# A change to a kernel

A Trainium2 kernel in raw Bass. Each change is traced through the code before it is run; then its result is given, and at the end why.

## The inputs

From the reference program:

~~~python
kernel_name = 'mk_conv_seq_d2_conv_nhwc192_r4_908793'
~~~

The reference program's inputs, by name, type and shape:

~~~text
x: float32 [32, 56, 56, 48]
L0_conv_W1: float32 [16, 48]
L0_conv_b1: float32 [16]
L0_conv_W2: float32 [16, 16]
L0_conv_b2: float32 [16]
L0_conv_mask_token: float32 [8, 16]
L0_conv_Wh: float32 [2304, 16]
L0_conv_bh: float32 [2304]
L0_conv_Wd: float32 [16, 48]
L0_conv_bd: float32 [16]
L0_conv_Wu: float32 [48, 16]
L0_conv_bu: float32 [48]
L1_conv_ln1_g: float32 [48]
L1_conv_ln1_b: float32 [48]
L1_conv_w_qkv: float32 [48, 144]
L1_conv_b_qkv: float32 [144]
L1_conv_bias_table: float32 [169, 6]
L1_conv_w_proj: float32 [48, 48]
L1_conv_b_proj: float32 [48]
L1_conv_ln2_g: float32 [48]
L1_conv_ln2_b: float32 [48]
L1_conv_w_ffn1: float32 [3, 3, 48, 192]
L1_conv_bn1_scale: float32 [192]
L1_conv_bn1_shift: float32 [192]
L1_conv_w_ffn2: float32 [1, 1, 192, 48]
L1_conv_bn2_scale: float32 [48]
L1_conv_bn2_shift: float32 [48]
~~~

## The kernel

This version passes the check below. Parts that the changes do not touch are left out, as marked.

~~~python
from contextlib import ExitStack
import numpy as np
import concourse.bass as bass
from concourse import mybir
F32 = mybir.dt.float32
F32R = mybir.dt.float32r
ALU = mybir.AluOpType
ACT = mybir.ActivationFunctionType
AX = mybir.AxisListType
B, H, W, C = 32, 56, 56, 48
D, M = 16, 8
WS, SHIFT, HEADS = 7, 3, 6
HD = C // HEADS
HID = 4 * C
N = WS * WS
NWC = W // WS
HW = H * W
SCALE = 0.17677669529663687
EPS = 1e-3
TAPS = 9
GI = 128 // D
# ... lines 22 to 25 left out
T1 = R1 * W
C1 = H // R1
FIRST = 2
STORES = 5
BO = 64
PP = BO + C
# ... lines 32 to 38 stand in the diff
TY = WS * YW
XP = W + SHIFT
class Pack:
    def __init__(self, shapes):
        self.place, self.width = {}, 0
        for name, (rows, cols) in shapes.items():
            self.place[name] = (rows, self.width, cols)
            self.width += cols
    def at(self, tile, name):
        rows, start, cols = self.place[name]
# ... lines 49 to 51 left out
        for name, (rows, start, cols) in self.place.items():
# ... lines 53 to 60 left out
})
PACK2 = Pack({
    "wq": (PP, PP), "wk": (PP, PP), "wv": (PP, 2 * C), "wvd": (PP, PP), "wp": (PP, PP),
# ... lines 64 to 71 stand in the diff
    "s1": (HID // 2, 2), "t1": (HID // 2, 2), "s2": (C, 1), "t2": (C, 1),
})
def layer0(nc, x, pack, x1s):
    ctx = ExitStack()
    with ctx:
        def sb(name, shape, dtype=F32):
            return ctx.enter_context(nc.sbuf_tensor(name, shape, dtype))
        def sem(name):
            return ctx.enter_context(nc.semaphore(name))
# ... lines 81 to 93 left out
        part = sb("part", [128, C1])
# ... lines 95 to 103 left out
        ps = [ctx.enter_context(nc.psum_tensor(f"pa{i}", [128, 512], F32)) for i in range(8)]
# ... lines 105 to 113 left out
        lmax_done, nmax_done, exp_done, rsum_done, msel_done = (
# ... lines 115 to 119 left out
        def w(name):
            return PACK1.at(cw, name)
# ... lines 122 to 125 left out
        block = ctx.enter_context(nc.Block())
        @block.sync
        def _(sp):
# ... lines 129 to 133 left out
            def store(k, g):
                wrap = SHIFT * W
                for start, end, chunks in ((0, 3, 3), (3, 5, 5), (5, RC - 1, C1)):
                    sp.wait_ge(x1_done, (g * C1 + chunks) * PAIRS + 1)
                    for p in range(PAIRS):
                        pair = g * PAIRS + p
                        sp.dma_start(x1s[start:end, pair, :, :].rearrange("n c t -> c n t"),
                                     xt[k][:, p, wrap + start * T2:wrap + end * T2].rearrange(
                                         "c (n t) -> c n t", n=end - start)).then_inc(x_out[k], 16)
                        if start == 0:
                            sp.dma_start(x1s[RC - 1, pair, :, T2 - wrap:T2], xt[k][:, p, 0:wrap]).then_inc(x_out[k], 16)
                        if end == RC - 1:
                            sp.dma_start(x1s[RC - 1, pair, :, 0:T2 - wrap], xt[k][:, p, wrap + end * T2:HW]).then_inc(x_out[k], 16)
# ... lines 147 to 172 left out
        def _(pe):
            pe.wait_ge(weights_in, 16)
            pe.wait_ge(wu_set, 1)
            with pe.Fori(0, GROUPS // 2) as gg:
                for k in range(2):
                    g = gg * 2 + k
                    pe.wait_ge(x_in[k], gg * (PAIRS * 16) + PAIRS * 16)
                    for c in range(C1 + 2):
                        if c == FIRST:
                            pe.wait_ge(x_rest_in[k], gg * (PAIRS * 16) + PAIRS * 16)
                        if c < C1:
                            if c == 1:
                                pe.wait_ge(x1_done, g * (C1 * PAIRS) + 1)
                            for p in range(PAIRS):
                                if c >= 2 and p % 2 == 0:
                                    pe.wait_ge(relu_done, (g * C1 + c - 2) * 2 + p // 2 + 1)
                                mm = pe.matmul(ps[2 * (c % 2) + p // 2][64 * (p % 2):64 * (p % 2) + 64, 0:T1],
# ... lines 190 to 242 left out
        def _(act):
            act.wait_ge(weights_in, 16)
            act.wait_ge(pad_zero, 1)
            with act.Fori(0, GROUPS // 2) as gg:
                for k in range(2):
                    g = gg * 2 + k
                    for c in range(C1 + 1):
                        if c < C1:
                            if c >= 2:
                                act.wait_ge(down_split, g * C1 + c - 1)
                            for q in range(2):
                                act.wait_ge(in_mm, (g * C1 + c) * 2 + q + 1)
                                for i in range(2):
                                    rows = slice(64 * q + 32 * i, 64 * q + 32 * i + 32)
                                    ins = act.activation(mid[rows, c % 2, :], ps[2 * (c % 2) + q][64 * i + 32:64 * i + 64, 0:T1],
# ... lines 258 to 262 left out
                        if c >= 1:
                            act.wait_ge(w2_done, g * C1 + c)
                            act.activation(feat[:, cols(c - 1)], ps[4 + (c - 1) % 2][:, 0:T1], ACT.Identity,
                                           bias=w("b2")).then_inc(feat_done, 1)
# ... lines 267 to 277 left out
        def _(dve):
# ... lines 279 to 283 left out
            with dve.Fori(0, GROUPS // 2) as gg:
                for k in range(2):
                    g = gg * 2 + k
                    for c in range(C1 + 2):
                        if c < C1:
                            if c >= 2:
                                dve.wait_ge(w2_done, g * C1 + c - 1)
                            for q in range(2):
                                dve.wait_ge(down_done, (g * C1 + c) * 2 + q + 1)
                                for i in range(2):
                                    rows = slice(64 * q + 32 * i, 64 * q + 32 * i + 32)
                                    ins = dve.tensor_scalar(hidden[rows, c % 2, :], ps[2 * (c % 2) + q][64 * i:64 * i + 32, 0:T1],
# ... lines 296 to 310 left out
                    for c in range(C1):
# ... lines 312 to 314 left out
                        dve.tensor_tensor_reduce(out=hidden[:, c % 2, :], in0=ps[6 + c % 2][:, 0:T1], in1=feat[:, cols(c)],
                                                 scale=1.0, scalar=0.0, op0=ALU.mult, op1=ALU.add,
# ... lines 317 to 332 left out
                    for i in range(GI):
                        ins = dve.tensor_scalar(cwt_hi[:, :, i, :], cw_hi[:, :, :], image[:, i:i + 1], None, op0=ALU.mult)
                    ins.then_inc(cwt_hi_set, 1)
                    dve.wait_ge(cw_lo_set, g + 1)
                    for i in range(GI):
                        ins = dve.tensor_scalar(cwt_lo[:, :, i, :], cw_lo[:, :, :], image[:, i:i + 1], None, op0=ALU.mult)
# ... lines 339 to 345 left out
def attention(nc, x1s, pack, x2s, ys):
    ctx = ExitStack()
    with ctx:
        def sb(name, shape, dtype=F32):
            return ctx.enter_context(nc.sbuf_tensor(name, shape, dtype))
        def sem(name):
            return ctx.enter_context(nc.semaphore(name))
        cw = sb("cw2", [128, PACK2.width])
        wqs, wks, wvs = sb("wqs", [PP, PP]), sb("wks", [PP, PP]), sb("wvs", [PP, 2 * C])
        bqs, bks, bvs, bps = sb("bqs", [PP, 1]), sb("bks", [PP, 1]), sb("bvs", [PP, 1]), sb("bps", [PP, 1])
        bias = sb("bias", [2 * N, 2, 2, HN])
        xin = [sb(f"xin{a}", [PP, WS, XP]) for a in range(2)]
        xres = [sb(f"xres{a}", [PP, WS, W]) for a in range(2)]
        xc = sb("xc", [PP, T2])
        sum_r = sb("sum_r", [PP, PP], F32R)
        sq = sb("sq", [PP, T2])
        sq_hi, sq_lo = sb("sq_hi", [PP, T2], F32R), sb("sq_lo", [PP, T2], F32R)
        sq2_hi, sq2_lo = sb("sq2_hi", [PP, T2], F32R), sb("sq2_lo", [PP, T2], F32R)
        lnv = sb("lnv", [PP, T2])
        rstd = sb("rstd", [PP, T2])
        h = sb("h", [PP, NWC, 2, N])
# ... lines 367 to 380 stand in the diff
        ps_s = [ctx.enter_context(nc.psum_tensor(f"ps_s{i}", [128, 512], F32)) for i in range(3)]
        ps_t = ctx.enter_context(nc.psum_tensor("ps_t", [128, 2, 512], F32))
# ... lines 383 to 388 stand in the diff
        sq_split, sq2_split = sem("sq_split"), sem("sq2_split")
# ... lines 390 to 408 stand in the diff
        def each_chunk(body):
            split = (RC - 1) * pairs // 2
            last = CHUNKS // 2 - 1
# ... lines 412 to 417 left out
            body(CHUNKS - 2, last, 0, 1)
            body(CHUNKS - 1, last, 1, 1)
        def at_edges(n):
# ... lines 421 to 426 stand in the diff
        @block.sync
        def _(sp):
            sp.dma_start(cw[:, :], pack).then_inc(weights_in, 16)
            def load(n, a):
                for i in range(2):
                    sp.dma_start(xin[a][BO * i:BO * i + C, :, 0:W],
                                 x1s[n, C * i:C * i + C, :].rearrange("c (r n) -> c r n", r=WS)).then_inc(x_in[a], 16)
            def store(n, a):
                sp.wait_ge(x2_set, n + 1)
                sp.wait_ge(y_set, n + 1)
                for i in range(2):
                    sp.dma_start(x2s[n, C * i:C * i + C, :].rearrange("c (r n) -> c r n", r=WS),
                                 xo[a][BO * i:BO * i + C, :, :]).then_inc(x2_out[a], 16)
# ... lines 440 to 458 stand in the diff
                sp.wait_ge(y_out[a], CHUNKS // 2 * 32)
        @block.gpsimd
        def _(pool):
            for a in range(2):
                ins = pool.memset(xin[a][:, :, :], 0.0)
# ... lines 464 to 479 stand in the diff
                pool.tensor_tensor(sq_lo[:, :], sq[:, :], sq_hi[:, :], ALU.subtract).then_inc(sq_split, 1)
# ... lines 481 to 492 stand in the diff
                    pool.wait_ge(s_mm, n * NWC - NWC)
                for win in range(NWC):
# ... lines 495 to 506 stand in the diff
                    pool.wait_ge(y_out[a], m * 32)
                pool.tensor_tensor(y[a][:, :, 1:1 + W], xc2[:, :].rearrange("c (r n) -> c r n", r=WS),
                                   rstd2[:, :].rearrange("c (r n) -> c r n", r=WS), ALU.mult).then_inc(ymul_done, 1)
            def body(n, m, a, low):
                before2, before, after, after2 = at_edges(n)
                if after:
# ... lines 513 to 534 stand in the diff
        def _(pe):
            pe.wait_ge(weights_in, 16)
            for i, name in enumerate(("wq", "wk", "wvd")):
                mm = pe.matmul(ps_m[0][0:PP, i:i + 1], w(name), w("be1"), start=True, stop=True)
            mm.then_inc(bias_mm, 1)
            pe.wait_ge(biases, 3)
            pe.matmul(ps_m[0][0:PP, 3:4], w("wp"), bvs[:, :], start=True, stop=True).then_inc(bp_mm, 1)
            pe.wait_ge(pad_set, 1)
            pe.wait_ge(folded, 3)
            def scores(n, d, a):
# ... lines 545 to 547 left out
                for win in (2 * d, 2 * d + 1):
                    if win >= 3:
                        pe.wait_ge(s_biased, n * NWC + win - 2)
                    elif at_edges(n)[1]:
                        pe.wait_ge(s_biased, n * NWC + (-1, 0, -2)[win])
                    pe.matmul(ps_s[win % 3][0:2 * N, 0:HN], qbd[a][:, win, :],
                              kex[a][:, win, :, :].rearrange("c h k -> c (h k)"), start=True, stop=True).then_inc(s_mm, 1)
            def transposes(n, d):
                t = n * DUOS + d
                pe.wait_ge(exp_done, t + 1)
                if not isinstance(n, int) or t >= 1:
                    pe.wait_ge(pt_set, t)
                for i in range(2):
                    for j in range(HEADS // 2):
# ... lines 562 to 581 stand in the diff
                pe.matmul(ps_m[bank][0:PP, 0:T2], sum_r[:, :], hi[:, :], start=True, stop=False)
                pe.matmul(ps_m[bank][0:PP, 0:T2], sum_r[:, :], lo[:, :], start=False, stop=True).then_inc(signal, 1)
            def center(n, a):
                pe.wait_ge(wrapped, n + 1)
                misc(0, w("center"), xin[a][:, :, SHIFT:XP], center_mm)
# ... lines 587 to 592 left out
            def keys(n):
                misc(0, wks[:, :], h[:, :, 0, :], k_mm)
            def value_rows(n, half):
                if half == 0:
                    pe.wait_ge(h_twice, n + 1)
                    pe.wait_ge(q_set, n * 2 + 2)
                else:
                    pe.wait_ge(k_set, n + 1)
                for i in range(4):
                    win = 4 * half + i
# ... lines 603 to 614 stand in the diff
            def variance2(n):
                pe.wait_ge(sq2_split, n + 1)
                sum_squares(1, sq2_hi, sq2_lo, var2_mm)
# ... lines 618 to 625 stand in the diff
                if before:
                    transposes(n - 1, 3)
                if before2:
# ... lines 629 to 666 stand in the diff
            pe.wait_ge(ln_done, 1)
            keys(0)
            pe.wait_ge(vones_set, 1)
            value_rows(0, 0)
            value_rows(0, 1)
# ... lines 672 to 685 stand in the diff
        @block.scalar
        def _(act):
            act.preload_act_table_set("natural_log_exp_and_others")
            def wrap(n, m, a):
                act.wait_ge(x_in[a], m * 32 + 32)
                act.activation(xin[a][:, :, W:XP], xin[a][:, :, 0:SHIFT], ACT.Copy).then_inc(wrapped, 1)
            def centered(n):
# ... lines 693 to 699 stand in the diff
                act.activation(sq_hi[:, :], ps_m[0][0:PP, 0:T2], ACT.Square).then_inc(squared, 1)
            def ln(n):
                act.wait_ge(var_mm, n + 1)
                act.activation(lnv[:, :], ps_m[0][0:PP, 0:T2], ACT.Ln, bias=w("eps"), scale=1 / C).then_inc(ln_done, 1)
            def rsqrt(n):
                act.wait_ge(ln_done, n + 1)
                act.activation(rstd[:, :], lnv[:, :], ACT.Exp, scale=-0.5).then_inc(rstd_done, 1)
            def queries(n, a):
                act.wait_ge(q_mm, n + 1)
                if at_edges(n)[0]:
                    act.wait_ge(s_mm, n * NWC - NWC)
                for i in range(2):
                    rows = slice(BO * i, BO * i + C)
                    act.activation(qbd[a][rows, :, i * N:(i + 1) * N], ps_m[1][rows, 0:T2].rearrange("c (w k) -> c w k", w=NWC),
                                   ACT.Identity, bias=bqs[rows, :]).then_inc(q_set, 1)
            def keys(n):
                act.wait_ge(k_mm, n + 1)
                if at_edges(n)[1]:
# ... lines 718 to 747 stand in the diff
                if at_edges(n)[1]:
                    act.wait_ge(ymul_done, n)
                act.activation(xc2[:, :], ps_m[1][0:PP, 0:T2], ACT.Copy).then_inc(xc2_copied, 1)
                act.activation(sq2[:, :], ps_m[1][0:PP, 0:T2], ACT.Square)
                act.activation(sq2_hi[:, :], ps_m[1][0:PP, 0:T2], ACT.Square).then_inc(squared2, 1)
            def ln2(n):
                act.wait_ge(var2_mm, n + 1)
                act.activation(lnv2[:, :], ps_m[1][0:PP, 0:T2], ACT.Ln, bias=w("eps"), scale=1 / C).then_inc(ln2_done, 1)
            def rsqrt2(n):
                act.wait_ge(ln2_done, n + 1)
# ... lines 758 to 763 stand in the diff
                    transposed(n - 1, 2)
                    exps(n - 1, 3)
                if after:
                    centered(n + 1)
                if before:
                    transposed(n - 1, 3)
                if after:
                    squares()
# ... lines 772 to 779 stand in the diff
                if after:
                    rsqrt(n + 1)
                if before2:
                    ln2(n - 2)
                exps(n, 1)
                if before2:
# ... lines 786 to 802 stand in the diff
            centered(0)
            squares()
            ln(0)
# ... lines 806 to 810 left out
            n = CHUNKS - 1
            transposed(n, 2)
            exps(n, 3)
            centered2(n - 1)
# ... lines 815 to 830 stand in the diff
            dve.tensor_scalar(wks[:, :], w("wk"), w("g1"), None, op0=ALU.mult).then_inc(folded, 1)
            dve.tensor_scalar(wvs[:, :], w("wv"), w("g1"), None, op0=ALU.mult).then_inc(folded, 1)
            masked = w("masked").rearrange("q (s k) -> q s k", s=4)
            for s in range(4):
                dve.tensor_tensor(bias[:, s // 2, s % 2, :].rearrange("q (h k) -> q h k", h=HEADS),
                                  w("rel").rearrange("q (h k) -> q h k", h=HEADS),
                                  masked[:, s, :].unsqueeze(1).to_broadcast([2 * N, HEADS, N]), ALU.add).then_inc(tables, 1)
            dve.wait_ge(bias_mm, 1)
            dve.tensor_scalar(bqs[:, :], ps_m[0][0:PP, 0:1], w("bq"), SCALE, op0=ALU.add, op1=ALU.mult).then_inc(biases, 1)
            dve.tensor_scalar(bks[:, :], ps_m[0][0:PP, 1:2], w("bk"), None, op0=ALU.add).then_inc(biases, 1)
            dve.tensor_scalar(bvs[:, :], ps_m[0][0:PP, 2:3], w("bv"), None, op0=ALU.add).then_inc(biases, 1)
            dve.wait_ge(bp_mm, 1)
# ... lines 843 to 849 stand in the diff
                i = d % 2
                for k in range(2):
                    win = 2 * d + k
                    dve.wait_ge(s_mm, n * NWC + win + 1)
                    if k == 0 and (not isinstance(n, int) or t >= 2):
                        dve.wait_ge(t_mm, t - 1)
                    dve.tensor_tensor(s_sb[i][:, k, :], ps_s[win % 3][0:2 * N, 0:HN],
                                      bias[:, low, int(win == NWC - 1), :], ALU.add).then_inc(s_biased, 1)
# ... lines 858 to 867 stand in the diff
            def normalize(n):
                dve.wait_ge(rstd_done, n + 1)
                if at_edges(n)[1]:
# ... lines 871 to 938 stand in the diff
        def sb(name, shape, dtype=F32):
            return ctx.enter_context(nc.sbuf_tensor(name, shape, dtype))
        def sem(name):
            return ctx.enter_context(nc.semaphore(name))
        half = HID // 2
# ... lines 944 to 959 left out
        ps_f = [ctx.enter_context(nc.psum_tensor(f"ps_f{i}", [128, 512], F32)) for i in range(2)]
# ... lines 961 to 970 left out
        def w(name):
            return PACK3.at(cw, name)
        def by_column(tile):
            return tile[:, :].rearrange("q (k m) -> q k m", k=3)
        block = ctx.enter_context(nc.Block())
        @block.sync
        def _(sp):
            sp.dma_start(cw[:, :], pack).then_inc(weights_in, 16)
            def load_rows(pair, a, tile, first, channels, shift, move, signal):
# ... lines 980 to 982 left out
                to = (SHIFT + 1 - shift) * YW - move
# ... lines 984 to 991 left out
                to = (skip + 1 - shift) * YW
# ... lines 993 to 1032 left out
        def _(pool):
            for row in (0, H - 1):
                ins = pool.memset(ya[:, row * YW:(row + 1) * YW], 0.0)
# ... lines 1036 to 1044 left out
        def _(pe):
            def convolve(bank, a, c, k):
                rows = slice(c * R1, (c + 1) * R1)
# ... lines 1048 to 1170 left out
def program(nc, x, pack1, pack2, pack3, out):
    scratch = (RC, B // 2, 2 * C, T2)
    x1s = nc.dram_tensor("x1_chunks", scratch, F32, kind="Internal").ap()
# ... lines 1174 to 1180 left out
def packed_layer0(W1, b1, W2, b2, mask_token, Wh, bh, Wd, bd, Wu, bu):
# ... lines 1182 to 1199 left out
    return PACK1.filled({
        "w1d": w1d, "w2": w2, "mt": mt, "wh": wh, "bh": bht, "wu": wu,
        "b1": np.tile(b1, GI), "b2": np.tile(b2, GI), "bd": np.tile(bd, GI), "bu": np.tile(bu, 2),
# ... lines 1203 to 1205 left out
def both(v):
    out = np.zeros((PP,) + v.shape[1:], np.float32)
    out[0:C] = v
    out[BO:PP] = v
    return out
# ... lines 1211 to 1215 left out
def packed_attention(ln1_g, ln1_b, w_qkv, b_qkv, bias_table, w_proj, b_proj, ln2_g, ln2_b):
    r, c = (v.reshape(-1) for v in np.meshgrid(np.arange(WS), np.arange(WS), indexing="ij"))
    place = (r[:, None] - r[None, :] + WS - 1) * (2 * WS - 1) + (c[:, None] - c[None, :] + WS - 1)
    rel = bias_table[place].transpose(0, 2, 1)
    cut = WS - SHIFT
    row_cut = (r[:, None] < cut) != (r[None, :] < cut)
    col_cut = (c[:, None] < cut) != (c[None, :] < cut)
    none = np.zeros((N, N), bool)
    masked = np.stack([none, col_cut, row_cut, row_cut | col_cut], 1) * np.float32(-100.0)
    wv = np.zeros((PP, 2 * C), np.float32)
# ... lines 1226 to 1239 stand in the diff
        "wvd": diagonal(w_qkv[:, third[2]]), "wp": diagonal(w_proj),
        "g1": both(ln1_g), "be1": both(ln1_b), "bq": both(b_qkv[third[0]]), "bk": both(b_qkv[third[1]]),
# ... lines 1242 to 1249 stand in the diff
    half = HID // 2
    taps = w_ffn1.transpose(1, 0, 2, 3)
    wa = taps.reshape(3, 3 * C, HID)[:, 0:128].transpose(1, 0, 2)
    wb = both(taps[:, 2, rest:].reshape(C, HID))
    wf2 = w_ffn2.reshape(2, half, C).transpose(1, 0, 2)
    return PACK3.filled({
        "wa": wa, "wb": wb, "wf2": wf2, "s1": bn1_scale.reshape(2, half).T, "t1": bn1_shift.reshape(2, half).T,
# ... lines 1257 to 1278 left out
~~~

## The check

Each version is built for the chip and then run in the instruction-level simulator with its race detector on. The run must end, and the outputs must be finite and agree with the reference within bounds. A version can fail by a data race, a semaphore race, a deadlock, NaN or inf, wrong values, a read of memory that it has not written, or a refusal by the build. The simulator fills memory that was never written with NaN and refuses most reads of bytes that still belong to an earlier tile.

## Change 1, to the kernel above

~~~diff
--- before.py
+++ after.py
@@ -32,7 +32,8 @@
 T2 = WS * W
 RC = H // WS
 CHUNKS = RC * B // 2
-OP = BO + C + HEADS
+QP = BO + N
+VW = 2 * HD + 2
 HN = HEADS * N
 DUOS = NWC // 2
 YW = W + 2
@@ -64,8 +65,7 @@
     "g1": (PP, 1), "be1": (PP, 1), "bq": (PP, 1), "bk": (PP, 1), "bv": (PP, 1), "bp": (PP, 1),
     "g2": (PP, 1), "be2": (PP, 1), "rel": (2 * N, HN), "masked": (2 * N, 4 * N),
     "center": (PP, PP), "sum": (PP, PP), "head": (PP, HEADS), "eps": (PP, 1),
-    "couple": (2 * N, 2), "vones": (2 * N, HEADS // 2 * HEADS), "den": (OP, PP),
-    "ident": (2 * N, 2 * N),
+    "couple": (2 * N, 2), "own": (2 * N, 2 * HD), "ident": (2 * N, 2 * N), "pick": (QP, 2 * N),
 })
 PACK3 = Pack({
     "wa": (128, 3 * HID), "wb": (PP, HID), "wf2": (HID // 2, 2 * C),
@@ -367,14 +367,13 @@
         ks = sb("ks", [PP, NWC, N])
         qbd = [sb(f"qbd{a}", [PP, NWC, 2 * N]) for a in range(2)]
         kex = [sb(f"kex{a}", [PP, NWC, HEADS, N]) for a in range(2)]
-        vex = [sb(f"vex{a}", [2 * N, NWC, HEADS // 2, 2 * BO]) for a in range(2)]
+        vs = [sb(f"vs{a}", [2 * N, NWC * 2 * (HEADS // 2), VW]) for a in range(2)]
         s_sb = [sb(f"s{i}", [2 * N, 2, HN]) for i in range(2)]
         mx = [sb(f"mx{i}", [2 * N, 2, HEADS]) for i in range(2)]
-        pt = [sb(f"pt{i}", [2 * N, 2 * HN + OP - 2 * N]) for i in range(2)]
-        osb = [sb(f"osb{a}", [OP, WS, W]) for a in range(2)]
-        lnd = sb("lnd", [PP, T2])
-        rden = sb("rden", [PP, T2])
-        odiv = sb("odiv", [PP, T2])
+        pt = [sb(f"pt{d}", [2 * N, 2, HEADS // 2, 2, N]) for d in range(DUOS)]
+        rden = [sb(f"rden{half}", [QP, 4 * HEADS]) for half in range(2)]
+        on = [sb(f"on{a}", [QP, NWC, C]) for a in range(2)]
+        ot = sb("ot", [PP, WS, W])
         xo = [sb(f"xo{a}", [PP, WS, W]) for a in range(2)]
         xc2, sq2, lnv2, rstd2 = sb("xc2", [PP, T2]), sb("sq2", [PP, T2]), sb("lnv2", [PP, T2]), sb("rstd2", [PP, T2])
         y = [sb(f"y{a}", [PP, WS, YW]) for a in range(2)]
@@ -383,6 +382,7 @@
         ps_o = ctx.enter_context(nc.psum_tensor("ps_o", [128, 512], F32))
         ps_m = [ctx.enter_context(nc.psum_tensor(f"ps_m{i}", [128, 512], F32)) for i in range(2)]
         weights_in, xin_zeroed, zeroed, vones_set = sem("at_weights_in"), sem("xin_zeroed"), sem("at_zeroed"), sem("vones_set")
+        o_rows_set = sem("o_rows_set")
         folded, bias_mm, biases, bp_mm, tables, pad_set = (
             sem("folded"), sem("bias_mm"), sem("biases"), sem("bp_mm"), sem("tables"), sem("pad_set"))
         sum_set = sem("sum_set")
@@ -390,19 +390,21 @@
         x_in = [sem(f"at_x_in{a}") for a in range(2)]
         x2_out = [sem(f"x2_out{a}") for a in range(2)]
         y_out = [sem(f"y_out{a}") for a in range(2)]
-        wrapped, xres_set = sem("wrapped"), sem("xres_set")
+        xres_in = [sem(f"xres_in{a}") for a in range(2)]
+        wrapped = sem("wrapped")
         center_mm, xc_copied, squared, var_mm, ln_done, rstd_done, h_done, h_twice = (
             sem("center_mm"), sem("xc_copied"), sem("squared"), sem("var_mm"), sem("ln_done"), sem("rstd_done"), sem("h_done"),
             sem("h_twice"))
         q_mm, q_set, k_mm, k_set, v_mm, v_set, kex_set = (
             sem("q_mm"), sem("q_set"), sem("k_mm"), sem("k_set"), sem("v_mm"), sem("v_set"), sem("kex_set"))
-        o_set, den_mm, lnd_done, rden_set, odiv_set, proj_mm, x2_set = (
-            sem("o_set"), sem("den_mm"), sem("lnd_done"), sem("rden_set"), sem("odiv_set"), sem("proj_mm"), sem("x2_set"))
+        rden_set, o_set, ot_mm, ot_set, proj_mm, x2_set = (
+            sem("rden_set"), sem("o_set"), sem("ot_mm"), sem("ot_set"), sem("proj_mm"), sem("x2_set"))
         center2_mm, xc2_copied, squared2, var2_mm, ln2_done, rstd2_done, ymul_done, y_set = (
             sem("center2_mm"), sem("xc2_copied"), sem("squared2"), sem("var2_mm"), sem("ln2_done"), sem("rstd2_done"),
             sem("ymul_done"), sem("y_set"))
-        s_mm, s_biased, max_done, shifted, exp_done, t_mm, pt_set, pv_mm = (
-            sem("s_mm"), sem("s_biased"), sem("max_done"), sem("shifted"), sem("exp_done"), sem("t_mm"), sem("pt_set"), sem("pv_mm"))
+        s_mm, s_biased, max_done, shifted, pool_shifted, exp_done, t_mm, pt_set, pv_mm = (
+            sem("s_mm"), sem("s_biased"), sem("max_done"), sem("shifted"), sem("pool_shifted"), sem("exp_done"), sem("t_mm"),
+            sem("pt_set"), sem("pv_mm"))
         def w(name):
             return PACK2.at(cw, name)
         pairs = B // 2
@@ -421,6 +423,8 @@
             if isinstance(n, int):
                 return n >= 2, n >= 1, n + 1 < CHUNKS, n + 2 < CHUNKS
             return True, True, True, True
+        def by_head(tile):
+            return tile[:, :, :].rearrange("q w (h k) -> q (w h) k", h=HEADS)
         def windows(ap):
             return ap.rearrange("c (r w k) -> c w r k", r=WS, w=NWC)
         block = ctx.enter_context(nc.Block())
@@ -440,19 +444,31 @@
                     sp.dma_start(ys[n, C * i:C * i + C, :].rearrange("c (r n) -> c r n", r=WS),
                                  y[a][BO * i:BO * i + C, :, :]).then_inc(y_out[a], 16)
             def load_ahead(n, a):
-                sp.wait_ge(xres_set, n + 1)
                 sp.wait_ge(center_mm, n + 1)
                 load(n + 2, a)
+            def load_residual(n, a):
+                if at_edges(n)[0]:
+                    sp.wait_ge(x2_set, n - 1)
+                for i in range(2):
+                    sp.dma_start(xres[a][BO * i:BO * i + C, :, :],
+                                 x1s[n, C * i:C * i + C, :].rearrange("c (r n) -> c r n", r=WS)).then_inc(xres_in[a], 16)
             sp.wait_ge(xin_zeroed, 1)
             load(0, 0)
             load(1, 1)
-            load_ahead(0, 0)
-            load_ahead(1, 1)
+            sp.wait_ge(zeroed, 1)
+            for n in range(2):
+                load_residual(n, n)
+            for n in range(2):
+                load_ahead(n, n)
             with sp.Fori(1, CHUNKS // 2 - 1) as m:
                 for a in range(2):
                     load_ahead(m * 2 + a, a)
+                    load_residual(m * 2 + a, a)
                     store(m * 2 + a - 2, a)
-            for n in range(CHUNKS - 4, CHUNKS):
+            for n in range(CHUNKS - 2, CHUNKS):
+                load_residual(n, n % 2)
+                store(n - 2, n % 2)
+            for n in range(CHUNKS - 2, CHUNKS):
                 store(n, n % 2)
             for a in range(2):
                 sp.wait_ge(x2_out[a], CHUNKS // 2 * 32)
@@ -464,16 +480,13 @@
             ins.then_inc(xin_zeroed, 1)
             for a in range(2):
                 pool.memset(qbd[a][:, :, :], 0.0)
-                pool.memset(y[a][:, :, :], 0.0)
-                ins = pool.memset(pt[a][:, 2 * HN:], 0.0)
+                pool.memset(xres[a][:, :, :], 0.0)
+                ins = pool.memset(y[a][:, :, :], 0.0)
             ins.then_inc(zeroed, 1)
-            pool.wait_ge(zeroed, 2)
             pool.wait_ge(weights_in, 16)
-            ones = w("vones").rearrange("q (j h) -> q j h", j=HEADS // 2)
             for a in range(2):
-                for win in range(NWC):
-                    for o in (C, BO + C):
-                        ins = pool.tensor_copy(vex[a][:, win, :, o:o + HEADS], ones)
+                ins = pool.tensor_copy(vs[a][:, :, 2 * HD:VW],
+                                       w("couple").unsqueeze(1).to_broadcast([2 * N, NWC * 2 * (HEADS // 2), 2]))
             ins.then_inc(vones_set, 1)
             def split_squares(n):
                 pool.wait_ge(squared, n + 1)
@@ -481,12 +494,17 @@
             def split_squares2(n):
                 pool.wait_ge(squared2, n + 1)
                 pool.tensor_tensor(sq2_lo[:, :], sq2[:, :], sq2_hi[:, :], ALU.subtract).then_inc(sq2_split, 1)
-            def twice(n):
-                pool.wait_ge(rstd_done, n + 1)
+            def before_twice(n):
+                pool.wait_ge(h_done, n + 1)
                 if at_edges(n)[1]:
                     pool.wait_ge(v_mm, n * 2)
-                pool.tensor_tensor(h[:, :, 1, :].rearrange("c w (r k) -> c w r k", r=WS), windows(xc[:, :]), windows(rstd[:, :]),
-                                   ALU.mult).then_inc(h_twice, 1)
+            def twice():
+                pool.tensor_copy(h[:, :, 1, :], h[:, :, 0, :]).then_inc(h_twice, 1)
+            def shift(n):
+                pool.wait_ge(max_done, n * DUOS + 2)
+                pool.tensor_tensor(by_head(s_sb[1]), by_head(s_sb[1]),
+                                   mx[1][:, :, :].rearrange("q w h -> q (w h)").unsqueeze(2).to_broadcast([2 * N, 2 * HEADS, N]),
+                                   ALU.subtract).then_inc(pool_shifted, 1)
             def keys(n, a):
                 pool.wait_ge(k_set, n + 1)
                 if at_edges(n)[0]:
@@ -495,12 +513,6 @@
                     pool.tensor_tensor(kex[a][:, win, :, :],
                                        ks[:, win, :].unsqueeze(1).to_broadcast([PP, HEADS, N]),
                                        w("head").unsqueeze(2).to_broadcast([PP, HEADS, N]), ALU.mult).then_inc(kex_set, 1)
-            def divide(n, a):
-                pool.wait_ge(rden_set, n + 1)
-                if at_edges(n)[1]:
-                    pool.wait_ge(proj_mm, n)
-                pool.tensor_tensor(odiv[:, :], osb[a][0:PP, :, :].rearrange("c r n -> c (r n)"), rden[:, :],
-                                   ALU.mult).then_inc(odiv_set, 1)
             def normalize2(n, m, a):
                 pool.wait_ge(rstd2_done, n + 1)
                 if at_edges(n)[0]:
@@ -513,22 +525,23 @@
                     split_squares(n + 1)
                 if before2:
                     split_squares2(n - 2)
+                shift(n)
+                if after:
+                    before_twice(n + 1)
+                if before2:
                     normalize2(n - 2, m - 1, a)
                 if after:
-                    twice(n + 1)
-                if before:
-                    divide(n - 1, 1 - a)
-                if after:
+                    twice()
                     keys(n + 1, 1 - a)
             split_squares(0)
-            twice(0)
+            before_twice(0)
+            twice()
             keys(0, 0)
             body.engine = pool
             each_chunk(body)
             last = CHUNKS // 2 - 1
             split_squares2(CHUNKS - 2)
             normalize2(CHUNKS - 2, last, 0)
-            divide(CHUNKS - 1, 1)
             split_squares2(CHUNKS - 1)
             normalize2(CHUNKS - 1, last, 1)
         @block.tensor
@@ -562,20 +575,29 @@
                         part = slice(j * 2 * N, (j + 1) * 2 * N)
                         mm = pe.transpose(ps_t[0:2 * N, i, part], s_sb[d % 2][:, i, part], w("ident"))
                 mm.then_inc(t_mm, 1)
-            def values(n, d, a):
-                t = n * DUOS + d
-                pe.wait_ge(pt_set, t + 1)
-                if d == 0:
+            def values(n, half, a):
+                pe.wait_ge(pt_set, n * DUOS + 2 * half + 2)
+                if half == 0:
                     pe.wait_ge(v_set, n * 2 + 2)
-                if d % 2 == 0 and (not isinstance(n, int) or t >= 2):
-                    pe.wait_ge(o_set, n * 2 + d // 2)
-                for i in range(2):
-                    win = 2 * d + i
+                if not isinstance(n, int) or n * 2 + half >= 1:
+                    pe.wait_ge(o_set, n * 2 + half)
+                for i in range(4):
+                    win = 4 * half + i
                     for j in range(HEADS // 2):
-                        start = i * HN + j * 2 * N
-                        mm = pe.matmul(ps_o[0:OP, (win % 4) * OP:(win % 4 + 1) * OP], vex[a][:, win, j, 0:OP],
-                                       pt[d % 2][:, start:start + OP], start=j == 0, stop=j == HEADS // 2 - 1)
+                        for img in range(2):
+                            block = (win * 2 + img) * (HEADS // 2) + j
+                            mm = pe.matmul(ps_o[BO * img:BO * img + N, (i * (HEADS // 2) + j) * VW:(i * (HEADS // 2) + j + 1) * VW],
+                                           pt[win // 2][:, win % 2, j, img, :], vs[a][:, block, :], start=True, stop=True)
                 mm.then_inc(pv_mm, 1)
+            def outputs(n, a):
+                pe.wait_ge(o_set, n * 2 + 2)
+                if at_edges(n + 1)[2]:
+                    pe.wait_ge(v_set, n * 2 + 5)
+                for win in range(NWC):
+                    for img in range(2):
+                        mm = pe.matmul(ps_m[1][BO * img:BO * img + C, win * N:(win + 1) * N], on[a][:, win, :],
+                                       w("pick")[:, img * N:(img + 1) * N], start=True, stop=True)
+                mm.then_inc(ot_mm, 1)
             def misc(bank, lhs, rhs, signal):
                 pe.matmul(ps_m[bank][0:PP, 0:T2], lhs, rhs, start=True, stop=True).then_inc(signal, 1)
             def sum_squares(bank, hi, lo, signal):
@@ -603,12 +625,9 @@
                     mm = pe.matmul(ps_m[1 - half][0:2 * N, i * 2 * C:(i + 1) * 2 * C],
                                    h[:, win, :, :].rearrange("c i k -> c (i k)"), wvs[:, :], start=True, stop=True)
                 mm.then_inc(v_mm, 1)
-            def denominators(n, a):
-                pe.wait_ge(o_set, n * 2 + 2)
-                misc(0, w("den"), osb[a][:, :, :].rearrange("c r n -> c (r n)"), den_mm)
             def project(n):
-                pe.wait_ge(odiv_set, n + 1)
-                misc(1, w("wp"), odiv[:, :], proj_mm)
+                pe.wait_ge(ot_set, n + 1)
+                misc(1, w("wp"), ot[:, :, :], proj_mm)
             def center2(n, a):
                 pe.wait_ge(x2_set, n + 1)
                 misc(1, w("center"), xo[a][:, :, :], center2_mm)
@@ -618,8 +637,6 @@
             def body(n, m, a, low):
                 before2, before, after, _ = at_edges(n)
                 scores(n, 0, a)
-                if before:
-                    values(n - 1, 2, 1 - a)
                 pe.wait_ge(v_set, n * 2 + 2)
                 if after:
                     center(n + 1, 1 - a)
@@ -629,38 +646,33 @@
                     center2(n - 2, a)
                 scores(n, 1, a)
                 if before:
-                    values(n - 1, 3, 1 - a)
+                    values(n - 1, 1, 1 - a)
                 if after:
                     variance(n + 1)
                 transposes(n, 0)
                 scores(n, 2, a)
                 if before2:
                     variance2(n - 2)
-                values(n, 0, a)
-                if before2:
                     pe.wait_ge(ln2_done, n - 1)
                 if after:
                     pe.wait_ge(ln_done, n + 2)
                     queries(n + 1)
-                if before:
-                    denominators(n - 1, 1 - a)
                 transposes(n, 1)
                 scores(n, 3, a)
                 if after:
-                    if before:
-                        pe.wait_ge(lnd_done, n)
                     keys(n + 1)
                     value_rows(n + 1, 0)
-                values(n, 1, a)
+                values(n, 0, a)
+                if before:
+                    outputs(n - 1, 1 - a)
                 if after:
                     value_rows(n + 1, 1)
                 transposes(n, 2)
                 if before:
-                    if after:
-                        pe.wait_ge(v_set, n * 2 + 3)
                     project(n - 1)
             pe.wait_ge(biases, 4)
             pe.wait_ge(sum_set, 1)
+            pe.wait_ge(o_rows_set, 1)
             center(0, 0)
             variance(0)
             queries(0)
@@ -672,14 +684,12 @@
             body.engine = pe
             each_chunk(body)
             n = CHUNKS - 1
-            values(n, 2, 1)
             center2(n - 1, 0)
             transposes(n, 3)
             variance2(n - 1)
-            values(n, 3, 1)
-            pe.wait_ge(lnd_done, n)
-            denominators(n, 1)
+            values(n, 1, 1)
             pe.wait_ge(ln2_done, n)
+            outputs(n, 1)
             project(n)
             center2(n, 1)
             variance2(n)
@@ -693,7 +703,6 @@
                 act.wait_ge(center_mm, n + 1)
                 if at_edges(n)[1]:
                     act.wait_ge(h_done, n)
-                    act.wait_ge(h_twice, n)
                 act.activation(xc[:, :], ps_m[0][0:PP, 0:T2], ACT.Copy).then_inc(xc_copied, 1)
             def squares():
                 act.activation(sq[:, :], ps_m[0][0:PP, 0:T2], ACT.Square)
@@ -718,30 +727,24 @@
                     act.wait_ge(kex_set, n * NWC)
                 act.activation(ks[:, :, :], ps_m[0][0:PP, 0:T2].rearrange("c (w k) -> c w k", w=NWC),
                                ACT.Identity, bias=bks[:, :]).then_inc(k_set, 1)
-            def outputs(n, half, a):
-                act.wait_ge(pv_mm, n * DUOS + 2 * half + 2)
-                for i, rows in enumerate((slice(0, BO), slice(BO, OP))):
-                    ins = act.activation(
-                        osb[a][rows, :, half * 4 * WS:(half + 1) * 4 * WS].rearrange("c r (w k) -> c w r k", w=4),
-                        ps_o[rows, 0:4 * OP].rearrange("c (w n) -> c w n", w=4)[:, :, i * N:(i + 1) * N].rearrange(
-                            "c w (r k) -> c w r k", r=WS), ACT.Copy)
-                ins.then_inc(o_set, 1)
-            def reciprocals(n):
-                act.wait_ge(den_mm, n + 1)
-                act.activation(lnd[:, :], ps_m[0][0:PP, 0:T2], ACT.Ln).then_inc(lnd_done, 1)
-                act.wait_ge(lnd_done, n + 1)
+            def outputs(n):
+                act.wait_ge(ot_mm, n + 1)
                 if at_edges(n)[1]:
-                    act.wait_ge(odiv_set, n)
-                act.activation(rden[:, :], lnd[:, :], ACT.Exp, scale=-1.0).then_inc(rden_set, 1)
+                    act.wait_ge(proj_mm, n)
+                act.activation(ot[:, :, :].rearrange("c r (w k) -> c w r k", w=NWC),
+                               ps_m[1][0:PP, 0:T2].rearrange("c (w r k) -> c w r k", w=NWC, r=WS), ACT.Copy).then_inc(ot_set, 1)
             def exps(n, d):
-                act.wait_ge(shifted, n * DUOS + d + 1)
+                if d == 1:
+                    act.wait_ge(pool_shifted, n + 1)
+                else:
+                    act.wait_ge(shifted, n * (DUOS - 1) + (1, 0, 2, 3)[d])
                 act.activation(s_sb[d % 2][:, :, :], s_sb[d % 2][:, :, :], ACT.Exp).then_inc(exp_done, 1)
             def transposed(n, d):
                 t = n * DUOS + d
                 act.wait_ge(t_mm, t + 1)
-                if not isinstance(n, int) or t >= 2:
-                    act.wait_ge(pv_mm, t - 1)
-                act.activation(pt[d % 2][:, 0:2 * HN].rearrange("q (w n) -> q w n", w=2), ps_t[0:2 * N, :, 0:HN],
+                if at_edges(n)[1]:
+                    act.wait_ge(pv_mm, n * 2 + d // 2 - 1)
+                act.activation(pt[d][:, :, :, :, :].rearrange("q w j i n -> q w (j i n)"), ps_t[0:2 * N, :, 0:HN],
                                ACT.Copy).then_inc(pt_set, 1)
             def centered2(n):
                 act.wait_ge(center2_mm, n + 1)
@@ -758,6 +761,10 @@
                 if at_edges(n)[1]:
                     act.wait_ge(ymul_done, n)
                 act.activation(rstd2[:, :], lnv2[:, :], ACT.Exp, scale=-0.5).then_inc(rstd2_done, 1)
+            def y_affine(n, a):
+                act.wait_ge(ymul_done, n + 1)
+                act.activation(y[a][:, :, 1:1 + W], y[a][:, :, 1:1 + W], ACT.Identity, bias=w("be2"),
+                               scale=w("g2")).then_inc(y_set, 1)
             def body(n, m, a, low):
                 before2, before, after, after2 = at_edges(n)
                 if before:
@@ -772,8 +779,6 @@
                 exps(n, 0)
                 if before2:
                     centered2(n - 2)
-                if before:
-                    outputs(n - 1, 1, 1 - a)
                 if after:
                     ln(n + 1)
                 transposed(n, 0)
@@ -786,17 +791,18 @@
                     rsqrt2(n - 2)
                 if after:
                     queries(n + 1, 1 - a)
-                if before:
-                    reciprocals(n - 1)
                 transposed(n, 1)
                 exps(n, 2)
+                if before2:
+                    y_affine(n - 2, a)
                 if after:
                     keys(n + 1)
                 if after2:
                     wrap(n + 2, m + 1, a)
-                outputs(n, 0, a)
+                if before:
+                    outputs(n - 1)
             act.wait_ge(weights_in, 16)
-            act.wait_ge(zeroed, 2)
+            act.wait_ge(zeroed, 1)
             act.wait_ge(xin_zeroed, 1)
             wrap(0, 0, 0)
             wrap(1, 0, 1)
@@ -815,16 +821,15 @@
             transposed(n, 3)
             ln2(n - 1)
             rsqrt2(n - 1)
-            outputs(n, 1, 1)
-            reciprocals(n)
+            outputs(n)
+            y_affine(n - 1, 0)
             centered2(n)
             ln2(n)
             rsqrt2(n)
+            y_affine(n, 1)
         @block.vector
         def _(dve):
-            for a in range(2):
-                ins = dve.memset(vex[a][:, :, :, :], 0.0)
-            ins.then_inc(zeroed, 1)
+            dve.memset(ps_o[BO // 2:BO, :], 1.0).then_inc(o_rows_set, 1)
             dve.wait_ge(weights_in, 16)
             dve.tensor_copy(sum_r[:, :], w("sum")).then_inc(sum_set, 1)
             dve.tensor_scalar(wqs[:, :], w("wq"), w("g1"), SCALE, op0=ALU.mult, op1=ALU.mult).then_inc(folded, 1)
@@ -843,7 +848,7 @@
             dve.tensor_scalar(bps[:, :], ps_m[0][0:PP, 3:4], w("bp"), None, op0=ALU.add).then_inc(biases, 1)
             dve.wait_ge(biases, 4)
             dve.wait_ge(tables, 4)
-            dve.wait_ge(zeroed, 2)
+            dve.wait_ge(zeroed, 1)
             dve.engine_nop().then_inc(pad_set, 1)
             def add_tables(n, d, low):
                 t = n * DUOS + d
@@ -858,10 +863,14 @@
             def shift(n, d):
                 t = n * DUOS + d
                 i = d % 2
-                s4 = s_sb[i][:, :, :].rearrange("q w (h k) -> q (w h) k", h=HEADS)
+                s4 = by_head(s_sb[i])
                 dve.wait_ge(s_biased, n * NWC + 2 * d + 2)
                 mxi = mx[i][:, :, :].rearrange("q w h -> q (w h)")
+                if d == 3:
+                    dve.wait_ge(pool_shifted, n + 1)
                 dve.tensor_reduce(mxi, s4, AX.X, ALU.max).then_inc(max_done, 1)
+                if d == 1:
+                    return
                 dve.wait_ge(max_done, t + 1)
                 dve.tensor_tensor(s4, s4, mxi.unsqueeze(2).to_broadcast([2 * N, 2 * HEADS, N]),
                                   ALU.subtract).then_inc(shifted, 1)
@@ -871,68 +880,67 @@
                     dve.wait_ge(v_mm, n * 2)
                 dve.tensor_tensor(h[:, :, 0, :].rearrange("c w (r k) -> c w r k", r=WS), windows(xc[:, :]), windows(rstd[:, :]),
                                   ALU.mult).then_inc(h_done, 1)
+            def outputs(n, half, a):
+                part = ps_o[0:QP, 0:4 * (HEADS // 2) * VW].rearrange("q (g v) -> q g v", v=VW)
+                dve.wait_ge(pv_mm, n * 2 + half + 1)
+                if at_edges(n)[1]:
+                    dve.wait_ge(o_set, n * 2 + half - 1)
+                dve.reciprocal(rden[half][:, :].rearrange("q (g i) -> q g i", i=2), part[:, :, 2 * HD:VW]).then_inc(rden_set, 1)
+                dve.wait_ge(rden_set, n * 2 + half + 1)
+                if half == 0 and at_edges(n)[0]:
+                    dve.wait_ge(ot_mm, n - 1)
+                dve.tensor_tensor(on[a][:, 4 * half:4 * half + 4, :].rearrange("q w (j i d) -> q (w j) i d", j=HEADS // 2, i=2),
+                                  part[:, :, 0:2 * HD].rearrange("q g (i d) -> q g i d", i=2),
+                                  rden[half][:, :].rearrange("q (g i) -> q g i", i=2).unsqueeze(3).to_broadcast(
+                                      [QP, 4 * (HEADS // 2), 2, HD]), ALU.mult).then_inc(o_set, 1)
             def residual(n, m, a):
                 dve.wait_ge(proj_mm, n + 1)
-                dve.wait_ge(xres_set, n + 1)
+                dve.wait_ge(xres_in[a], m * 32 + 32)
                 if at_edges(n)[0]:
                     dve.wait_ge(x2_out[a], m * 32)
                 rolled = ps_m[1][0:PP, 0:T2].rearrange("c (r n) -> c r n", r=WS)
                 cut = W - SHIFT
-                dve.tensor_tensor(xo[a][:, :, SHIFT:W], rolled[:, :, 0:cut], xres[a][:, :, 0:cut], ALU.add)
-                dve.tensor_tensor(xo[a][:, :, 0:SHIFT], rolled[:, :, cut:W], xres[a][:, :, cut:W], ALU.add).then_inc(x2_set, 1)
-            def residual_in(n, a):
-                dve.wait_ge(wrapped, n + 1)
-                if at_edges(n)[0]:
-                    dve.wait_ge(x2_set, n - 1)
-                dve.tensor_scalar(xres[a][:, :, :], xin[a][:, :, SHIFT:XP], bps[:, 0:1], None, op0=ALU.add).then_inc(xres_set, 1)
+                dve.scalar_tensor_tensor(out=xo[a][:, :, SHIFT:W], in0=rolled[:, :, 0:cut], scalar=bps[:, 0:1],
+                                         in1=xres[a][:, :, SHIFT:W], op0=ALU.add, op1=ALU.add)
+                dve.scalar_tensor_tensor(out=xo[a][:, :, 0:SHIFT], in0=rolled[:, :, cut:W], scalar=bps[:, 0:1],
+                                         in1=xres[a][:, :, 0:SHIFT], op0=ALU.add, op1=ALU.add).then_inc(x2_set, 1)
             def value_rows(n, half, a):
                 dve.wait_ge(v_mm, n * 2 + half + 1)
                 if half == 0 and at_edges(n)[0]:
-                    dve.wait_ge(pv_mm, n * DUOS - DUOS)
-                rows = ps_m[1 - half][0:2 * N, 0:4 * 2 * C].rearrange("q (w i c) -> q w i c", w=4, i=2)
-                to = vex[a][:, half * 4:half * 4 + 4, :, :]
-                for head in range(HEADS):
-                    own = slice(head * HD, (head + 1) * HD)
-                    ins = dve.tensor_scalar(
-                        to[:, :, head // 2, 0:2 * BO].rearrange("q w (i c) -> q w i c", i=2)[:, :, :, own],
-                        rows[:, :, :, own], w("couple")[:, head % 2:head % 2 + 1], None, op0=ALU.mult)
-                ins.then_inc(v_set, 1)
-            def y_affine(n, a):
-                dve.wait_ge(ymul_done, n + 1)
-                dve.tensor_scalar(y[a][:, :, 1:1 + W], y[a][:, :, 1:1 + W], w("g2"), w("be2"),
-                                  op0=ALU.mult, op1=ALU.add).then_inc(y_set, 1)
+                    dve.wait_ge(pv_mm, n * 2 - 2)
+                blocks = 4 * 2 * (HEADS // 2)
+                dve.tensor_tensor(vs[a][:, half * blocks:(half + 1) * blocks, 0:2 * HD],
+                                  ps_m[1 - half][0:2 * N, 0:4 * 2 * C].rearrange("q (g c) -> q g c", g=blocks),
+                                  w("own").unsqueeze(1).to_broadcast([2 * N, blocks, 2 * HD]), ALU.mult).then_inc(v_set, 1)
             def body(n, m, a, low):
                 before2, before, after, _ = at_edges(n)
                 for d in range(2):
                     add_tables(n, d, low)
                     shift(n, d)
+                if before:
+                    outputs(n - 1, 1, 1 - a)
                 if after:
                     normalize(n + 1)
                 add_tables(n, 2, low)
                 shift(n, 2)
-                if before2:
-                    y_affine(n - 2, a)
                 add_tables(n, 3, low)
                 if after:
                     value_rows(n + 1, 0, 1 - a)
                 shift(n, 3)
+                outputs(n, 0, a)
                 if after:
                     value_rows(n + 1, 1, 1 - a)
                 if before:
                     residual(n - 1, m - 1 + a, 1 - a)
-                if after:
-                    residual_in(n + 1, 1 - a)
             normalize(0)
-            residual_in(0, 0)
             dve.wait_ge(vones_set, 1)
             value_rows(0, 0, 0)
             value_rows(0, 1, 0)
             body.engine = dve
             each_chunk(body)
             n = CHUNKS - 1
-            y_affine(n - 1, 0)
+            outputs(n, 1, 1)
             residual(n, CHUNKS // 2 - 1, 1)
-            y_affine(n, 1)
 def feed_forward(nc, x2s, ys, pack, out):
     ctx = ExitStack()
     with ctx:
@@ -1226,14 +1234,9 @@
     wv[0:C, 0:C] = w_qkv[:, 2 * C:]
     wv[BO:PP, C:] = w_qkv[:, 2 * C:]
     head = np.kron(np.eye(HEADS), np.ones((HD, 1)))
-    vones = np.zeros((2, N, HEADS // 2, HEADS), np.float32)
-    for j in range(HEADS // 2):
-        for i in range(2):
-            vones[i, :, j, 2 * j + i] = 1
-    den = np.zeros((OP, PP), np.float32)
-    for o in (0, BO):
-        den[o + C:o + C + HEADS, o:o + C] = head.T
-    den[C, C:BO] = 1
+    pick = np.zeros((QP, 2 * N), np.float32)
+    pick[0:N, 0:N] = np.eye(N)
+    pick[BO:QP, N:] = np.eye(N)
     third = [slice(i * C, (i + 1) * C) for i in range(3)]
     return PACK2.filled({
         "wq": diagonal(w_qkv[:, third[0]]), "wk": diagonal(w_qkv[:, third[1]]), "wv": wv,
@@ -1242,8 +1245,8 @@
         "bv": both(b_qkv[third[2]]), "bp": both(b_proj), "g2": both(ln2_g), "be2": both(ln2_b),
         "rel": np.concatenate([rel, rel]), "masked": np.concatenate([masked, masked]),
         "center": diagonal(np.eye(C) - 1 / C), "sum": diagonal(np.ones((C, C))),
-        "head": both(head), "eps": np.full(PP, EPS, np.float32), "couple": np.kron(np.eye(2), np.ones((N, 1))), "vones": vones, "den": den,
-        "ident": np.eye(2 * N),
+        "head": both(head), "eps": np.full(PP, EPS, np.float32), "couple": np.kron(np.eye(2), np.ones((N, 1))),
+        "own": np.kron(np.eye(2), np.ones((N, HD))), "ident": np.eye(2 * N), "pick": pick,
     })
 def packed_feed_forward(w_ffn1, bn1_scale, bn1_shift, w_ffn2, bn2_scale, bn2_shift):
     rest = 128 - 2 * C
~~~

### Trace

1. Hunks in order.
- Constants: OP goes; QP = 64+49 = 113 and VW = 18 arrive.
- PACK2: "vones" and "den" go; "own" (98,16) and "pick" (113,98) arrive.
- Buffers: vex becomes vs [98,48,18]; pt becomes four tiles; osb, lnd and odiv go; rden[2], on[2] and ot arrive.
- Semaphores: o_rows_set, xres_in, pool_shifted, ot_mm, ot_set.
- sync: xres filled by DMA, load_ahead loses its xres_set wait, the tail is reordered.
- Pool: xres memset, couple columns of vs, twice as a copy, shift of s_sb[1]; divide goes.
- PE: values by half into ps_o, outputs into ps_m[1], project from ot; denominators goes.
- ACT: outputs into ot, y_affine; reciprocals goes.
- DVE: memset of ps_o[32:64], outputs (reciprocal and multiply), residual with bps, value_rows in one instruction.
- Packing: pick and own filled.

2. Layout of values. In value_rows the PSUM columns are (w, img, c), and c splits into three 16-wide pairs, so `"q (g c) -> q g c"` with g = 24 gives g = (w*2+img)*3+j. PE reads `block = (win * 2 + img) * (HEADS // 2) + j`: equal. "own" keeps columns 0:8 for rows 0:49 and 8:16 for rows 49:98; "couple" in 16:18 sums each head. pt columns come from ps_t in order (j, img, query), matching `[2N, 2, 3, 2, N]`. So ps_o holds query rows at 0:49 and 64:113, 12 groups of 18 = 216 columns, within 512.

3. Does DVE read unwritten ps_o rows? `part = ps_o[0:QP, ...]` includes rows 49..63. `dve.memset(ps_o[BO // 2:BO, :], 1.0)` writes 32..63 and PE has `pe.wait_ge(o_rows_set, 1)` before any values. Matmuls with M=49 overwrite 32..48 only; the Trainium skill's PSUM page says first_mm clears bits, not data, and that inactive partitions keep theirs. Rows 49..63 stay 1, their reciprocal is 1, and on holds 1 there; pick rows 49..63 are zero, so they contribute 0.

4. Gap rows of ps_m[1]. PE outputs write 0:48 and 64:112; ACT reads 0:112. Rows 48..63 were written earlier by queries (0:112, 392 columns) and value_rows (0:98), so they are finite. They meet the gap rows of "wp", which the diagonal packing, laid out like both(), leaves zero; the body of diagonal is left out, but the passing code fed the same weights gap rows too. No NaN arises.

5. ps_m[1] ownership, middle body n. center2(n-2) waits x2_set n-1; variance2; `pe.wait_ge(ln2_done, n - 1)`; queries(n+1); value_rows(n+1,0) waits q_set 2(n+1)+2; outputs(n-1) waits v_set (n-1)*2+5 = 2n+3, exactly value_rows(n+1,0)'s increment; project waits ot_set n; residual sets x2_set n, which the next center2 awaits. In the last body no wait on v_set is made, but the last user was variance2(n-2), covered by ln2_done. In the tail, outputs(n) follows ln2_done n. In body 1, outputs(0) waits v_set 5 = value_rows(2,0).

6. ps_m[0] lost lnd_done with its matmul. keys(n+1) follows ln_done n+2; value_rows(n+1,1) waits k_set; the next center waits v_set. Nothing is left open.

7. Buffer reuse. ps_o: values(n,half) waits o_set 2n+half, all earlier outputs. pt[d]: transposed waits pv_mm 2n+d//2-1, which is values(n-1, d//2). vs[a]: value_rows(n,0) waits pv_mm 2n-2 = values(n-2,1). on[a]: half 0 waits ot_mm n-1 = PE outputs(n-2). ot: proj_mm n. rden[half]: o_set 2n+half-1. Each count matches.

8. The split shift. max_done still counts 4 per chunk, so Pool's 4n+2 is shift(n,1). shifted counts 3 per chunk; exps use 3n+1, 3n+2, 3n+3 for d = 0, 2, 3. mx[1] is overwritten at d=3 after `dve.wait_ge(pool_shifted, n + 1)`. s_sb[1] is rewritten by add_tables(n,3) after t_mm 4n+2, behind the Pool shift through exp and transpose.

9. twice now reads h[:, :, 0, :] after h_done. Does ACT overwrite anything Pool reads? xc and rstd no longer have a Pool reader, so dropping the h_twice wait in centered is sound. The next normalize waits v_mm, and value_rows half 0 had waited h_twice, so the copy's read is finished.

10. Residual. Old xres[j] was xin[j+3] plus bps; now xo[3:56] takes rolled[0:53] + x[3:56] and xo[0:3] takes rolled[53:56] + x[0:3]: same. load_residual waits `zeroed` for the memset and x2_set n-1 for the read two chunks back. residual waits xres_in[a] m*32+32, both DMAs of its slot; m-1+a is right for either parity. xin now has readers only in wrap and center; center_mm covers both, since center waits wrapped.

11. Deadlock, body n. ACT exps(n,1) needs Pool shift, which needs split_squares2(n-2), fed by centered2, earlier on ACT. DVE outputs(n-1,1) needs values(n-1,1), which PE issues after scores(n,1) and after transposed(n-1,3), early on ACT. normalize needs rsqrt(n+1), before exps(n,1). value_rows(n+1,0) needs Pool twice, after normalize2(n-2), fed by rsqrt2, before ACT's queries. PE outputs needs DVE value_rows(n+1,0), which needs only scores(n,3) and t_mm 4n+2. ACT outputs is last in its body; project and residual follow. On sync, load_ahead(n) follows store(n-3), whose y_set n-2 comes from body n-1; wrap(n+2) is in body n. No cycle appears.

12. Ends. sync loops k = 2..CHUNKS-3, then residual loads for the last two with stores of CHUNKS-4 and CHUNKS-3, then the last two stores: each chunk is stored once. y_affine runs n-2 in bodies, then CHUNKS-2 and CHUNKS-1. Symbolic n=2 gives residual(1) a wait for x2_out ≥ 0, harmless. zeroed is incremented once and all printed waits ask for 1.

13. Operand rules. Each DVE instruction has one PSUM input; three free dims in the outputs multiply (12,2,8), as in normalize. Pool touches SBUF only. Matmuls at output partition 64 have M of 49 or 48. Activation scale as [P,1] is allowed by the ScalarE page. SBUF falls: vex gave 24 KiB, vs takes 6.75 KiB, pt grows by about 4.5 KiB.

14. Weighing: no fault is found. The riskiest access is DVE's read of ps_o rows 49..63, closed by the memset and `pe.wait_ge(o_rows_set, 1)`; next is ps_m[1] under PE outputs, closed by `pe.wait_ge(v_set, n * 2 + 5)`. The forecast is a pass, with remaining doubt in the left-out lines.

Verdict before the run: it passes the check (chance of passing: 86 in 100).

### Result

The version passed the check. It also gave the right result on a Trainium2 chip.

## Why change 1 passed

A near version failed with a data race:

~~~text
RaceCondition: Single-core race (core 0)
WRITE(vs0) without proper synchronization with prior op WRITE(vs0) which is DVE instruction #444, but this WRITE is only synchronized with DVE instructions through #443.
Prior Instruction I-4799 : DVE Memset out=[dt.float32@vs0_set:[[864, 98], [1, 864]]] mode=Const constant=0 
Current Instruction I-2513 :  PL TensorCopy wait:S[at_weights_in]>=16 out=[dt.float32@vs0_set+16:[[864, 98], [18, 48], [1, 2]]] in=[dt.float32@cw2_set+1273:[[1487, 98], [0, 48], [1, 2]]] 
~~~

From that version to this one:

~~~diff
--- before.py
+++ after.py
@@ -456,5 +456,5 @@
             load(0, 0)
             load(1, 1)
-            sp.wait_ge(zeroed, 2)
+            sp.wait_ge(zeroed, 1)
             for n in range(2):
                 load_residual(n, n)
@@ -495,8 +495,9 @@
                 pool.wait_ge(squared2, n + 1)
                 pool.tensor_tensor(sq2_lo[:, :], sq2[:, :], sq2_hi[:, :], ALU.subtract).then_inc(sq2_split, 1)
-            def twice(n):
+            def before_twice(n):
                 pool.wait_ge(h_done, n + 1)
                 if at_edges(n)[1]:
                     pool.wait_ge(v_mm, n * 2)
+            def twice():
                 pool.tensor_copy(h[:, :, 1, :], h[:, :, 0, :]).then_inc(h_twice, 1)
             def shift(n):
@@ -526,11 +527,14 @@
                     split_squares2(n - 2)
                 shift(n)
+                if after:
+                    before_twice(n + 1)
                 if before2:
                     normalize2(n - 2, m - 1, a)
                 if after:
-                    twice(n + 1)
+                    twice()
                     keys(n + 1, 1 - a)
             split_squares(0)
-            twice(0)
+            before_twice(0)
+            twice()
             keys(0, 0)
             body.engine = pool
@@ -799,5 +803,5 @@
                     outputs(n - 1)
             act.wait_ge(weights_in, 16)
-            act.wait_ge(zeroed, 2)
+            act.wait_ge(zeroed, 1)
             act.wait_ge(xin_zeroed, 1)
             wrap(0, 0, 0)
@@ -826,7 +830,4 @@
         @block.vector
         def _(dve):
-            for a in range(2):
-                ins = dve.memset(vs[a][:, :, :], 0.0)
-            ins.then_inc(zeroed, 1)
             dve.memset(ps_o[BO // 2:BO, :], 1.0).then_inc(o_rows_set, 1)
             dve.wait_ge(weights_in, 16)
@@ -848,5 +849,5 @@
             dve.wait_ge(biases, 4)
             dve.wait_ge(tables, 4)
-            dve.wait_ge(zeroed, 2)
+            dve.wait_ge(zeroed, 1)
             dve.engine_nop().then_inc(pad_set, 1)
             def add_tables(n, d, low):
~~~

The change could most easily have broken at vs. The old vex was zeroed by DVE, and Pool wrote its ones columns only after `pool.wait_ge(zeroed, 2)`. The change removes that wait.

The near version still ran `ins = dve.memset(vs[a][:, :, :], 0.0)` on DVE. Pool's copy into `vs[a][:, :, 2 * HD:VW]` waited only for `at_weights_in`. The message names this pair: the DVE Memset, which is instruction #444, and the PL TensorCopy at `vs0_set+16`, synchronized with DVE only through #443. Either write could land last, and a late memset would erase the coupling columns. The rule is the checker's, shown by the message: two writes of the same bytes by different engines need an ordering wait.

The passing version has no such memset. Each byte of vs that is read is written by one engine alone. Pool fills columns 16 to 17 of all 48 blocks. The two halves of DVE `value_rows` fill columns 0 to 15, 24 blocks each. `dve.wait_ge(vones_set, 1)` stands before `value_rows`, and PE `values` waits for `pe.wait_ge(v_set, n * 2 + 2)`, so PE reads neither part early. With the memset gone, `zeroed` counts 1, and the sync, ACT and DVE waits ask for 1.

The trace in hindsight. The forecast was right. Step 2 (block and column layout) and step 7 (vs reuse by pv_mm) carry it, and step 12 counts `zeroed` correctly. No step asks what the removed `pool.wait_ge(zeroed, 2)` had ordered, or shows that vs is fully written with no memset, which is where the near version failed.

Step 11 is false in "which needs only scores(n,3) and t_mm 4n+2": `value_rows(n+1,0)` also waits for v_mm 2n+3 and pv_mm 2n. Both come earlier on PE, so no cycle follows. Step 5 is false in "In the last body no wait on v_set is made": only the wait inside `outputs` is skipped; the body keeps `pe.wait_ge(v_set, n * 2 + 2)`.

Step 4 rests on the left-out `diagonal`; the correct result settles that doubt.

To carry over. When a change removes a semaphore wait between a clearing write and a partial write on another engine, check that the clear is gone too. Then check that the remaining writers cover every byte that is read and are awaited before the first read.
